# A change to a kernel

A Trainium2 kernel in raw Bass. Each change is traced through the code before it is run; then its result is given, and at the end why.

## The inputs

From the reference program:

~~~python
kernel_name = 'mk_recurrent_d1_jaxref_r8_fd75f4'
~~~

The reference program's inputs, by name, type and shape:

~~~text
L0_attn_hidden: float32 [2, 1024, 128]
L0_attn_norm1_w: float32 [128]
L0_attn_norm2_w: float32 [128]
L0_attn_g_wq: float32 [128, 128]
L0_attn_g_kv_down: float32 [128, 32]
L0_attn_g_k_up: float32 [32, 32]
L0_attn_g_v_up: float32 [32, 32]
L0_attn_g_wo: float32 [128, 128]
L0_attn_l_wq: float32 [128, 128]
L0_attn_l_wk: float32 [128, 32]
L0_attn_l_wv: float32 [128, 32]
L0_attn_l_wo: float32 [128, 128]
L0_ffn_router_weight: float32 [8, 128]
L0_ffn_router_bias: float32 [8]
L0_ffn_gate_up_proj: float32 [8, 512, 128]
L0_ffn_gate_up_proj_bias: float32 [8, 512]
L0_ffn_down_proj: float32 [8, 128, 256]
L0_ffn_down_proj_bias: float32 [8, 128]
~~~

## The kernel

This version passes the check below. Parts that the changes do not touch are left out, as marked.

~~~python
import math
import concourse.bass as bass
from concourse import mybir
from contextlib import ExitStack
B, S, D = 2, 1024, 128
T = S // 128
H, KVH, HD = 16, 4, 8
J = H // KVH
WIN = 32
E, I = 8, 256
TOPK = 4
LIMIT, ALPHA = 7.0, 1.702
LN_EPS, RMS_EPS = 1e-5, 1e-6
# ... lines 14 to 19 stand in the diff
MAGIC = float(0x5F3759DF)
ROOT = 64.0 / 9.0
CH = 512
NCH = S // CH
IT = I // 128
WSCALE = 32.0
FAR = 32768.0
ACC = WSCALE * WSCALE
SILU_MAX = ALPHA * LIMIT / (1.0 + math.exp(-ALPHA * LIMIT))
HU = NCH * E * IT
DOWN_LAG = 3
FIRST_LOCAL, SECOND_LOCAL = 14, 72
PAIR_HALVES = 14
UNITS = [(b, t, kt) for b in range(B) for t in range(T) for kt in [t] + list(range(t))]
NU, NG = len(UNITS), len(UNITS) // B
ENDS = {u: UNITS[u][0] * T + UNITS[u][1] for u in range(NU) if u + 1 == NU or UNITS[u + 1][:2] != UNITS[u][:2]}
KEPT_BUSY = 8
LAG = 2
CLEARED, BANDED = (12, 17, 19, 23), 25
TURNS = {}
for end, tile in sorted(ENDS.items()):
    TURNS[max([end + 4] + [step + 2 * LAG + 1 for step in TURNS])] = tile
STAGES = [(b, ph) for ph in ("g", "l") for b in range(B)]
BETWEEN = range(1, 6)
HT = T // 2
HH = HT * HEADS
BLK = S // WIN
# ... lines 47 to 58 stand in the diff
NGUW = E
def schedule():
    def spread(main, side):
        out, at = [], 0
        for i, m in enumerate(main):
            to = (i + 1) * len(side) // len(main)
            out += [m] + side[at:to]
            at = to
        return out
    def Q(qh, first="stats", last="kz"):
        return [("Q", qh, k) for k in Q_STEPS[Q_STEPS.index(first):Q_STEPS.index(last) + 1]]
    def R(b, first="compare", last="wT1"):
        return [("R", b, k) for k in R_STEPS[R_STEPS.index(first):R_STEPS.index(last) + 1]]
    def G(lo, hi):
        return [("G", u) for u in range(lo, hi)]
    steps = []
# ... lines 75 to 81 stand in the diff
        for i, group in enumerate(groups):
            between[at + i] += group
# ... lines 84 to 90 stand in the diff
    taken = {0, 1, 5}
    for u, (b, t, kt) in enumerate(UNITS):
        tensor[max(u - 1, 0)] += 86 if t == kt else 0
    for end in ENDS:
        vector[end + 2] += 69
    for turn in TURNS:
        for i, (pe_load, dve_load) in enumerate(((45, 55), (11, 29), (30, 29))):
            tensor[turn + LAG * i] += pe_load
            vector[turn + LAG * i] += dve_load
    def room(items, at):
        used = {}
        for step in items:
            k = step[-1]
            while k in TENSOR_LOAD and (at in taken or tensor[at] + TENSOR_LOAD[k] > TENSOR_ROOM) or vector[at] + VECTOR_LOAD[k] > VECTOR_ROOM:
                at += 1
            if k in TENSOR_LOAD:
                taken.add(at)
            tensor[at] += TENSOR_LOAD.get(k, 0)
            vector[at] += VECTOR_LOAD[k]
            between[at].append(step)
            used[k] = at
            at += 2 if k == "norm" else 1
        return used
# ... lines 114 to 120 stand in the diff
            between[body["copies"] + 3] += Q(qh, "kz")
        free, emptied = body["project1"] + 1, body["rotate"]
        if qh in (3, 5):
            room(R(qh // 4, "wT0"), body["project1"] + 4)
    room(Q(6, "stats", "norm"), 65)
    for b, at in ((0, 8), (1, 36)):
        room(R(b, "compare", "weigh"), at)
    for u in range(NU + 2):
        steps += [("G", u)] + sorted(between[u], key=lambda step: step[-1] in TENSOR_LOAD)
    halves = 2 * (B * HU + DOWN_LAG)
    beside = [[] for _ in range(halves)]
    tail = [[("G", u)] + between[u] for u in range(NU + 2, max(TURNS) + 2 * LAG + 1)]
    for i, group in enumerate(tail):
        beside[1 + i * FIRST_LOCAL // len(tail)] += group
    for i, step in enumerate(Q(6, "xT", "kz") + Q(7)):
        beside[3 + 2 * i].append(step)
    for r in range(NPAIRS):
# ... lines 138 to 142 left out
        beside[at + 8].append(("L", r, "turn"))
        beside[at + 11].append(("L", r, "turn back"))
# ... lines 145 to 151 left out
    for n in range(B * HU + DOWN_LAG):
        for half in range(2):
            steps += [("F", n, half)] + beside[2 * n + half]
    steps += [("Y", B * NCH - 1, 0), ("Y", B * NCH - 1, 1), ("O", B * NCH - 1)]
    return steps
def gated_attention_moe_kernel(nc, hidden, n1, n2, g_wq, g_kvd, g_ku, g_vu, g_wo, l_wq, l_wk, l_wv, l_wo,
# ... lines 158 to 160 left out
    ACT = mybir.ActivationFunctionType
    AXX = mybir.AxisListType.X
    SCHEDULE = schedule()
    ctx = ExitStack()
    with ctx:
        def sb(name, shape, dt=fp32):
            return ctx.enter_context(nc.sbuf_tensor(name, shape, dt))
        def sem(name):
            return ctx.enter_context(nc.semaphore(name))
        k32 = sb("k32", [128, c32.shape[1]])
        ident = k32[:, 0:128]
        earlier = k32[:, 128:192]
        rope = {"g": k32[:, 192:320], "l": k32[:, 320:448]}
        on = sb("on", [128, 2, 128])
        wq_in = {"g": on[:, 0, :], "l": on[:, 1, :]}
        wkv_in = sb("wkv_in", [128, 2 * KVH * HD])
        kvd = sb("kvd", [128, 32])
# ... lines 178 to 187 stand in the diff
        guh = sb("guh", [128, 4 * E, 128], fp16)
        gul = sb("gul", [128, 4 * E, 128], fp16)
        dnT = sb("dnT", [128, 2 * E, D])
        dnb = sb("dnb", [E, D])
        xs = sb("xs", [128, B, T, D])
        x = sb("x", [128, B, T, D])
        xT = sb("xT", [128, HT * 128])
        xh = sb("xh", [128, B, S], fp16)
        xl = sb("xl", [128, B, S], fp16)
        xsq = sb("xsq", [128, HT, D])
        wide = xsq[:, 0:2, :].rearrange("p a b -> p (a b)")[:, 0:128 + WIN]
        stats = sb("stats", [128, HT, 6])
        mv = sb("mv", [128, HT, 2])
        rs = sb("rs", [128, 2, 4, HT])
        ntmp = sb("ntmp", [128, 2, HH])
        qk = sb("qk", [128, HH, HD])
        rot = sb("rot", [128, HH, HD])
# ... lines 205 to 214 left out
        P = sb("P", [128, 4, KVH * 512])
        vb = sb("vb", [128, B, BLK, KVH * VW])
        far = sb("far", [128, 128], fp16)
# ... lines 218 to 221 left out
        lg = sb("lg", [128, B, T, E])
# ... lines 223 to 238 left out
        ps = ctx.enter_context(nc.psum_tensor("ps", [128, 4096], fp32))
        def bank(i, n=1):
            return ps[:, i * 512:(i + n) * 512]
        PAIR = [bank(0, 2), bank(2, 2), bank(4, 2)]
        OB = bank(6)
        SIDE = bank(7)
        TURN = bank(3)
        LS = [bank(0), bank(1)]
        LO = bank(2)
        LOH = KVH * VW
        RING = [bank(4), bank(5), bank(6)]
        Y = bank(7)
        def local_p(lt):
            n = lt % 4
            at = (n % 2) * 4 * J * QW
            return P[:, n // 2, at:at + 4 * J * QW].rearrange("p (a j q) -> p a j q", a=4, j=J)
        def chain_bank(step):
# ... lines 256 to 263 stand in the diff
        s_gw = [sem(f"gate_up_weights_loaded_{i}") for i in range(E // 2)]
        s_ffn = sem("ffn_inputs_loaded")
        s_zero = sem("pads_written")
        s_band = sem("local_mask_written")
        s_vz = sem("v_blocks_cleared")
        s_vb = [sem(f"v_blocks_loaded_{b}") for b in range(B)]
        s_pw = sem("prep_product")
        s_pe_ = sem("prep_evacuated")
        s_tp = sem("ffn_weight_transposed")
        s_te = sem("ffn_weight_hi_written")
        s_tl = sem("ffn_weight_lo_written")
        s_x = [sem(f"x_loaded_{i}") for i in range(2 * B)]
        s_link = sem("vector_step")
        s_plink = sem("pool_step")
        s_xn = sem("normed")
        s_xtp = sem("x_transposed")
        s_xts = sem("xT_written")
        s_xh = sem("x_hi_written")
        s_xl = sem("x_lo_written")
        s_prj = sem("projected")
        s_pev = sem("projection_evacuated")
        s_sq = sem("squares_done")
        s_cos = sem("rope_cos_done")
        s_sin = sem("rope_sin_done")
        s_rot = sem("rotated")
# ... lines 289 to 295 stand in the diff
        s_cw = sem("combine_done")
        s_wtp = sem("combine_transposed")
        s_wts = sem("wT_written")
        s_wst = sem("combine_stored")
        s_wb = [sem(f"combine_broadcast_{i}") for i in range(2)]
        s_sc = sem("scores_done")
        s_ex = sem("exp_done")
        s_pv = sem("pv_done")
        s_lsc = sem("local_scores_done")
        s_lex = sem("local_exp_done")
        s_lpv = sem("local_pv_done")
        s_o = sem("o_evacuated")
        s_ot = sem("o_transposed")
        s_on = sem("o_normalised")
        s_ont = sem("on_transposed")
        s_ons = sem("onT_written")
        s_wo = sem("wo_done")
# ... lines 313 to 328 left out
        def _(sp):
# ... lines 330 to 333 left out
            for dst, src in ((kvd[:, :], g_kvd), (k32[:, :], c32), (kvu[:, 0:32], g_ku), (kvu[:, 32:64], g_vu),
                             (norm_w["g"][:, :], n1.rearrange("(p o) -> p o", o=1)), (wq_in["g"], g_wq),
                             (rw_in[:, :], r_w), (rb[:, :], r_b.rearrange("(o e) -> o e", o=1).to_broadcast([128, E]))):
                sp.dma_start(dst, src).then_inc(s_prep, 16)
# ... lines 338 to 341 left out
            for dst, src in ((gub_in[:, :], gu_b.rearrange("e (m j) -> (e m) j", j=128)), (dnb[:, :], dn_b),
                             (dn_in, dn_w.rearrange("e d i -> d e i"))):
                sp.dma_start(dst, src).then_inc(s_ffn, 16)
            for dst, src in ((norm_w["l"][:, :], n2.rearrange("(p o) -> p o", o=1)), (wo["g"][:, :], g_wo),
                             (wq_in["l"], l_wq), (wkv_in[:, 0:32], l_wk), (wkv_in[:, 32:64], l_wv), (wo["l"][:, :], l_wo)):
                sp.dma_start(dst, src).then_inc(s_att, 16)
# ... lines 348 to 357 left out
            def broadcast(g, half):
# ... lines 359 to 362 left out
                sp.dma_start(wb[:, es, :], w_dram[b, es, c * CH:(c + 1) * CH].rearrange("(o e) s -> o e s", o=1)
                             .to_broadcast([128, E // 2, CH])).then_inc(s_wb[half], 16)
            def qkv(qh, k):
                q, h = divmod(qh, 2)
                b, ph = STAGES[q]
                if k == "turn":
# ... lines 369 to 375 left out
                if k == "kz" and ph == "l":
# ... lines 377 to 384 left out
            def router(b, k):
                if k == "wT1":
# ... lines 387 to 404 left out
            steps = {"Q": qkv, "R": router, "F": ffn, "O": result}
            for kind, *args in SCHEDULE:
                if kind in steps:
                    steps[kind](*args)
            sp.wait_ge(s_st, B * NCH * 16)
        @block.tensor
        def _(pe):
# ... lines 412 to 415 left out
            side_read = [(s_pe_, 6)]
            def side_bank(read, count):
                pe.wait_ge(*side_read[0])
                side_read[0] = (read, count)
# ... lines 420 to 428 left out
            nc.tensor.transpose(SIDE[0:32, 0:128], kvd[:, :], ident).then_inc(s_pw, 1)
            nc.tensor.transpose(SIDE[:, 192:192 + E], rw_in[:, :], ident[0:E, 0:E]).then_inc(s_pw, 1)
            def first_weights():
                pe.wait_ge(s_pe_, 2)
                nc.tensor.matmul(SIDE[:, 128:192], kvdT[:, :], kvu[:, :], start=True, stop=True).then_inc(s_pw, 1)
            def weights(n):
                if n < NGUW:
                    pe.wait_ge(s_gw[n // 2], 16)
                if n == NGUW:
                    pe.wait_ge(s_ffn, 3 * 16)
                    pe.wait_ge(s_pe_, 4)
                    nc.tensor.transpose(SIDE[:, 256:256 + 4 * E], gub_in[:, :], ident[0:4 * E, 0:4 * E]).then_inc(s_pw, 1)
                if n >= NW:
                    return
                if n >= 3:
                    pe.wait_ge(s_te, n - 2)
                for i in range(4):
                    m = 4 * n + i
                    src = gu_in[:, m, :] if m < 4 * E else dn_in[:, (m - 4 * E) // IT, ((m - 4 * E) % IT) * 128:((m - 4 * E) % IT + 1) * 128]
                    last = nc.tensor.transpose(RING[n % 3][:, i * 128:(i + 1) * 128], src, ident)
                last.then_inc(s_tp, 1)
            def keep_busy(n):
                if n == 0:
# ... lines 452 to 462 stand in the diff
                    else:
                        pe.wait_ge(s_x1, b * T + (h + 1) * HT)
                    if 1 <= qh < 6:
                        side_bank(s_xts, qh + 1)
                    if qh >= 6:
                        value_bank_evacuated()
                        tokens_out[0] = qh + 1
                    for i in range(HT):
                        last = nc.tensor.transpose(XT[:, i * 128:(i + 1) * 128], x[:, b, h * HT + i, :], ident)
                    last.then_inc(s_xtp, 1)
                if k in ("project0", "project1"):
                    i = int(k[-1])
                    if i == 0:
                        pe.wait_ge(s_xts, qh + 1)
                        if qh == 0:
                            pe.wait_ge(s_pe_, 4)
                        if qh == 4:
                            pe.wait_ge(s_pe_, 7)
                    if 1 <= qh < 6:
                        side_bank(s_pev, 2 * qh + i + 1)
# ... lines 483 to 499 stand in the diff
                    if i == 0:
                        pe.wait_ge(s_cw, b + 1)
                    side_bank(s_wts, 2 * b + i + 1)
                    for j in range(HT):
                        last = nc.tensor.transpose(SIDE[0:E, j * 128:(j + 1) * 128], cw[:, i * HT + j, :], ident)
                    last.then_inc(s_wtp, 1)
            def scores(u):
                b, t, kt = UNITS[u]
                if kt == t:
# ... lines 509 to 515 stand in the diff
                banks = [PAIR[(2 * u + c // 2) % 3][:, (c % 2) * 512:(c % 2 + 1) * 512] for c in range(KVH)]
                for part in range(2):
                    if 2 * u + part > 2:
                        pe.wait_ge(s_ex, 2 * u + part - 2)
                    if kt == t:
                        queries = later[:, :].rearrange("p (o q) -> p o q", o=1).to_broadcast([128, J, 128])
                        for c in (2 * part, 2 * part + 1):
                            nc.tensor.matmul(banks[c], far[:, :], queries, start=True, stop=False)
                for c in range(KVH):
                    last = nc.tensor.matmul(banks[c], kT[32 * c:32 * c + 32, b, kt * 128:(kt + 1) * 128],
                                            qT[32 * c:32 * c + 32, b, :, t * 128:(t + 1) * 128], start=kt != t, stop=True)
                    if c % 2 == 1:
                        last.then_inc(s_sc, 1)
            def pv(u):
                b, t, kt = UNITS[u]
                p = b * T + t
                first = kt == t
                if first and p >= 1:
# ... lines 534 to 539 left out
            def o_transpose(p, at):
                if chain_bank(at) is SIDE:
                    side_bank(s_on, p + 1)
# ... lines 543 to 549 left out
            def on_transpose(p, at):
                if chain_bank(at) is SIDE:
                    side_bank(s_ons, p + 1)
# ... lines 553 to 556 left out
            def project_out(p, at):
                if chain_bank(at) is SIDE:
                    side_bank(s_x1, p + 1)
# ... lines 560 to 574 left out
            def local_scores(lt, half):
# ... lines 576 to 588 left out
                band = outside[:, :].rearrange("p (o q) -> p o q", o=1).to_broadcast([128, J, QW])
                for i in range(2):
                    nc.tensor.matmul(s[:, i * J * QW:(i + 1) * J * QW], far[:, :], band, start=True, stop=False)
# ... lines 592 to 595 left out
            def local_pv(r):
# ... lines 597 to 602 left out
                o = [LO[i * LOH:(i + 1) * LOH, :].rearrange("p (j q) -> p j q", q=128) for i in range(2)]
# ... lines 604 to 615 left out
            def local_step(r, k):
# ... lines 617 to 619 left out
                if k == "turn":
# ... lines 621 to 625 left out
                if k == "turn back":
# ... lines 627 to 635 left out
            def ffn(n, part):
# ... lines 637 to 639 left out
                def hidden(quarter, m, done):
                    if m >= 3:
                        pe.wait_ge(s_gs if (m - 3) % 2 == 0 else s_us, (m - 3) // 2 + 1)
                    for w, src in ((guh, xh), (guh, xl), (gul, xh)):
                        last = nc.tensor.matmul(RING[m % 3], w[:, 4 * e + quarter, :], src[:, b, x0:x0 + CH],
                                                start=(w, src) == (guh, xh), stop=w is gul)
# ... lines 646 to 671 left out
            def y_back(g, k):
                if k == 1:
# ... lines 674 to 676 left out
                    for i in range(CH // 128):
                        last = nc.tensor.transpose(LO[:, i * 128:(i + 1) * 128], yT[:, i * 128:(i + 1) * 128], ident)
                    last.then_inc(s_yt, 1)
            steps = {"P": first_weights, "Q": qkv, "R": router, "G": global_step, "S": local_scores, "L": local_step, "F": ffn, "Y": y_back,
                     "W": weights, "K": keep_busy}
            for kind, *args in SCHEDULE:
                if kind in steps:
                    steps[kind](*args)
        @block.scalar
        def _(act):
            def weights(n):
                if n >= NW:
                    return
                act.wait_ge(s_tp, n + 1)
                if n < NGUW:
                    nc.scalar.activation(gu_scaled[:, n, :], RING[n % 3], ACT.Copy, scale=WSCALE)
                    nc.scalar.activation(guh[:, 4 * n:4 * n + 4, :].rearrange("p a b -> p (a b)"), RING[n % 3], ACT.Copy,
                                         scale=WSCALE).then_inc(s_te, 1)
                else:
                    m = 4 * (n - NGUW)
                    nc.scalar.activation(dnT[:, m:m + 4, :].rearrange("p a b -> p (a b)"), RING[n % 3], ACT.Copy,
                                         scale=1.0 / (ALPHA * ACC)).then_inc(s_te, 1)
            def qkv(qh, k):
                q, h = divmod(qh, 2)
                b, ph = STAGES[q]
                banks = q_banks(qh)
                if k == "xT":
                    if qh in BETWEEN:
                        return
# ... lines 706 to 712 stand in the diff
                    act.wait_ge(s_pev, 2)
                    nc.scalar.activation(sq[:, :, :], qk[:, :, :], ACT.Square).then_inc(s_sq, 1)
                if k == "project0" and ph == "g":
                    act.wait_ge(s_xts, qh + 1)
                    nc.scalar.activation(xh[:, b, h * HT * 128:(h + 1) * HT * 128], xT[:, :], ACT.Copy, scale=WSCALE).then_inc(s_xh, 1)
            def router(b, k):
                if k == "rank":
                    act.wait_ge(s_lx, b + 1)
                    if b > 0:
                        act.wait_ge(s_wts, 2 * b)
                    nc.scalar.activation(cw[:, :, :], lg[:, b, :, :], ACT.Exp).then_inc(s_le, 1)
            def global_step(u):
                if 0 <= u < NU:
                    for part in range(2):
                        act.wait_ge(s_sc, 2 * u + part + 1)
                        if part == 0 and u >= 4:
                            act.wait_ge(s_pv, u - 3)
                        nc.scalar.activation(P[:, u % 4, part * 1024:(part + 1) * 1024], PAIR[(2 * u + part) % 3], ACT.Exp,
# ... lines 731 to 741 left out
            def local_step(r, k):
                if k == "values":
                    act.wait_ge(s_lpv, r + 1)
                    act.wait_ge(s_ot, B * T + r - 2)
                    nc.scalar.activation(oT[:, r % 3, :], LO, ACT.Copy).then_inc(s_o, 1)
# ... lines 747 to 756 left out
            def y_back(g, k):
# ... lines 758 to 760 left out
                else:
# ... lines 762 to 767 left out
                    nc.scalar.activation(YS[c], LO, ACT.Tanh,
                                         scale=0.5).then_inc(s_yth, 1)
            steps = {"Q": qkv, "R": router, "G": global_step, "E": local_job, "L": local_step, "F": ffn, "Y": y_back, "W": weights}
            for kind, *args in SCHEDULE:
                if kind in steps:
                    steps[kind](*args)
        @block.gpsimd
        def _(pool):
# ... lines 776 to 787 left out
            def key_after_query():
                link(nc.gpsimd.memset(far[:, :], FAR))
                link(nc.gpsimd.affine_select(out=far[:, :], in_=far[:, :], compare_op=ALU.is_ge, fill=0.0, base=0,
                                             pattern=[[1, 128]], channel_multiplier=-1))
                nc.gpsimd.affine_select(out=far[:, :], in_=far[:, :], compare_op=ALU.is_ge, fill=0.0, base=0,
# ... lines 793 to 814 left out
            def qkv(qh, k):
                h, ph = qh % 2, STAGES[qh // 2][1]
                if k == "project1":
# ... lines 818 to 823 left out
                    cos = rope[ph][:, h * HT * HD:(h + 1) * HT * HD].rearrange("p (t o d) -> p t o d", t=HT, o=1) \
                        .to_broadcast([128, HT, HEADS, HD])
                    nc.gpsimd.tensor_tensor(heads(rot), heads(qk), cos, ALU.mult).then_inc(s_cos, 1)
                if k == "squares":
                    pool.wait_ge(s_cos, qh + 1)
                    pool.wait_ge(s_sin, 2 * qh + 2)
                    nc.gpsimd.tensor_tensor(rot[:, :, :], rot[:, :, :], rtmp[:, :, :], ALU.add).then_inc(s_rot, 1)
# ... lines 831 to 835 left out
            def low_weights(n):
                pool.wait_ge(s_te, n + 1)
                nc.gpsimd.tensor_tensor(gul[:, 4 * n:4 * n + 4, :].rearrange("p a b -> p (a b)"), gu_scaled[:, n, :],
                                        guh[:, 4 * n:4 * n + 4, :].rearrange("p a b -> p (a b)"), ALU.subtract).then_inc(s_tl, 1)
            steps = {"Q": qkv, "G": global_step, "V": low_weights}
            for kind, *args in SCHEDULE:
                if kind in steps:
                    steps[kind](*args)
        @block.vector
        def _(dve):
# ... lines 846 to 850 left out
            def rsqrt(y, x, n, rounds=(0, 1)):
                t0, t1 = ntmp[:, 0, 0:n], ntmp[:, 1, 0:n]
                if 0 in rounds:
                    link(nc.vector.tensor_scalar(y.bitcast(i32), x.bitcast(i32), -0.5, MAGIC, ALU.mult, ALU.add))
                    link(nc.vector.scalar_tensor_tensor(t0, y, -0.5, y, ALU.mult, ALU.mult))
                    link(nc.vector.tensor_tensor(t1, t0, x, ALU.mult))
                    link(nc.vector.scalar_tensor_tensor(y, t1, 1.5, y, ALU.add, ALU.mult))
                if 1 in rounds:
                    link(nc.vector.tensor_tensor(t0, y, y, ALU.mult))
                    link(nc.vector.tensor_tensor(t1, t0, x, ALU.mult))
                    link(nc.vector.scalar_tensor_tensor(t0, t1, -10.0 / 3.0, t1, ALU.add, ALU.mult))
                    link(nc.vector.scalar_tensor_tensor(y, t0, 5.0, y, ALU.add, ALU.mult))
            def bcast(ap, n):
                m = ap.shape[1]
                return ap.rearrange("p (m o) -> p m o", o=1).to_broadcast([128, m, n])
            def projection_weights(ph):
                return nc.vector.tensor_scalar(wproj[ph][:, 0:H * HD].rearrange("p (j c d) -> p j c d", j=J, c=KVH),
                                               wq_in[ph].rearrange("p (c j d) -> p j c d", j=J, c=KVH),
                                               norm_w[ph][:, 0:1], None, ALU.mult)
            def weights(n):
                if n == NW:
                    dve.wait_ge(s_pw, 4)
                    bT = SIDE[:, 256:256 + 4 * E].rearrange("p (e m) -> p e m", m=4)
                    nc.vector.tensor_scalar(gub[:, :, 0:IT], bT[:, :, 0:IT], ALPHA, None, ALU.mult).then_inc(s_pe_, 1)
                    nc.vector.tensor_scalar(gub[:, :, IT:2 * IT], bT[:, :, IT:2 * IT], ACC, ACC, ALU.mult, ALU.add).then_inc(s_pe_, 1)
                    dve.wait_ge(s_att, 6 * 16)
                    projection_weights("l")
                    nc.vector.tensor_scalar(wproj["l"][:, H * HD:PROJ], wkv_in[:, :], norm_w["l"][:, 0:1], None, ALU.mult) \
                        .then_inc(s_pe_, 1)
            def qkv(qh, k):
                q, h = divmod(qh, 2)
                b, ph = STAGES[q]
                banks = q_banks(qh)
                ts = range(h * HT, (h + 1) * HT)
                if k == "stats" and ph == "g":
                    dve.wait_ge(s_x[qh], 16)
                    for i, t in enumerate(ts):
                        last = nc.vector.bn_stats(stats[:, i, :], xs[:, b, t, :])
                    link(last)
                    for i in range(HT):
                        last = nc.vector.bn_aggr(mv[:, i, :], stats[:, i, :])
                    link(last)
                    link(nc.vector.tensor_scalar(rs[:, qh % 2, 2, :], mv[:, :, 1], LN_EPS, ROOT, ALU.add, ALU.mult))
                    link(nc.vector.reciprocal(rs[:, qh % 2, 3, :], rs[:, qh % 2, 2, :]))
                    link(nc.vector.tensor_tensor(rs[:, qh % 2, 3, :], rs[:, qh % 2, 3, :], mv[:, :, 1], ALU.mult))
                    link(nc.vector.tensor_scalar(rs[:, qh % 2, 3, :], rs[:, qh % 2, 3, :], ROOT * ROOT, ROOT * RMS_EPS, ALU.mult, ALU.add))
                if k == "std" and ph == "g":
                    rsqrt(rs[:, qh % 2, 0:2, :].rearrange("p a t -> p (a t)"), rs[:, qh % 2, 2:4, :].rearrange("p a t -> p (a t)"), 2 * HT)
                if k == "norm" and ph == "g":
                    for i, t in enumerate(ts):
                        last = nc.vector.tensor_scalar(x[:, b, t, :], xs[:, b, t, :], mv[:, i, 0:1], rs[:, qh % 2, 0, i:i + 1],
                                                       ALU.subtract, ALU.mult)
                    last.then_inc(s_xn, 1)
                if k == "stats" and ph == "l":
                    s4 = xsq[:, :, :]
                    xx = x[:, b, h * HT:(h + 1) * HT, :]
                    dve.wait_ge(s_x1, b * T + (h + 1) * HT)
                    dve.wait_ge(s_band, 4)
                    link(nc.vector.tensor_tensor(s4, xx, xx, ALU.mult))
                    link(nc.vector.tensor_reduce(rs[:, qh % 2, 2, :], s4, AXX, ALU.add))
                    link(nc.vector.tensor_scalar(rs[:, qh % 2, 3, :], rs[:, qh % 2, 2, :], ROOT / D, ROOT * RMS_EPS, ALU.mult, ALU.add))
                if k == "std" and ph == "l":
                    rsqrt(rs[:, qh % 2, 1, :], rs[:, qh % 2, 3, :], HT)
# ... lines 914 to 920 stand in the diff
                if k in ("project0", "project1"):
                    i = int(k[-1])
                    if qh == 0:
                        dve.wait_ge(s_zero, 5)
# ... lines 925 to 933 stand in the diff
                                            r.rearrange("p (t o q) -> p t o q", o=1, q=1).to_broadcast([128, 2, KVH, HD]), ALU.mult) \
                        .then_inc(s_pev, 1)
                if k in ("swap", "squares"):
                    w = 0 if k == "swap" else 1
                    if qh > 0 and w == 0:
                        dve.wait_ge(s_rot, qh)
                    dve.wait_ge(s_pev, 2 * qh + 2)
                    sin = rope[ph][:, (T + h * HT) * HD:(T + (h + 1) * HT) * HD].rearrange("p (t o d w) -> p t o d w", t=HT, o=1, w=2)
                    q5 = qk[:, :, :].rearrange("p (t h) (d w) -> p t h d w", t=HT, w=2)
                    r5 = rtmp[:, :, :].rearrange("p (t h) (d w) -> p t h d w", t=HT, w=2)
                    nc.vector.tensor_tensor(r5[:, :, :, :, w], q5[:, :, :, :, 1 - w],
                                            sin[:, :, :, :, w].to_broadcast([128, HT, HEADS, HD // 2]), ALU.mult).then_inc(s_sin, 1)
                if k == "squares":
                    dve.wait_ge(s_sq, qh + 1)
                    link(nc.vector.tensor_reduce(msq[:, :], sq[:, :, :], AXX, ALU.add))
                if k == "newton1":
                    c = ROOT / (QKSCALE * QKSCALE)
                    link(nc.vector.tensor_scalar(msq[:, :], msq[:, :], c / HD, c * RMS_EPS, ALU.mult, ALU.add))
                    rsqrt(rn[:, :], msq[:, :], HH, (0,))
                if k == "newton2":
                    rsqrt(rn[:, :], msq[:, :], HH, (1,))
                if k == "rotate":
                    dve.wait_ge(s_rot, qh + 1)
                    link(nc.vector.tensor_tensor(rot[:, :, :], rot[:, :, :], bcast(rn[:, :], HD), ALU.mult))
                if k == "split":
                    if qh > 0:
                        for t in range(HT):
                            dve.wait_ge(s_turn[(qh - 1) % 2 * HT + t], 16 * ((qh - 1) // 2 + 1))
                    link(nc.vector.tensor_copy(stk[:, :, 0, :], rot[:, :, :]))
                    link(nc.vector.tensor_tensor(stk[:, :, 3, :], rot[:, :, :], stk[:, :, 0, :], ALU.subtract))
                if k == "copies":
                    st = stk[:, :, :, :].rearrange("p (t h) w d -> p t h w d", t=HT)
                    for w in range(2):
                        nc.vector.tensor_copy(st[:, :, 0:H, 1 + w, :], st[:, :, 0:H, 3 * w, :])
# ... lines 968 to 979 stand in the diff
            def router(b, k):
# ... lines 981 to 987 stand in the diff
                    nc.vector.tensor_tensor(cube(gt), other, mine, ALU.is_gt)
                    link(nc.vector.tensor_tensor(cube(eq), other, mine, ALU.is_equal))
                if k == "max":
                    link(nc.vector.tensor_reduce(mx[:, 0, :], lg[:, b, :, :], AXX, ALU.max))
                    nc.vector.tensor_tensor(lg[:, b, :, :], lg[:, b, :, :], bcast(mx[:, 0, :], E), ALU.subtract).then_inc(s_lx, 1)
                if k == "rank":
                    before = earlier.rearrange("p (o e) -> p o e", o=1).to_broadcast([128, T, E * E])
                    rows = eq.rearrange("p (t e) -> p t e", t=T)
                    link(nc.vector.tensor_tensor(rows, rows, before, ALU.mult))
                    link(nc.vector.tensor_tensor(gt, gt, eq, ALU.add))
                if k == "choose":
                    link(nc.vector.tensor_reduce(rank[:, :], gt.rearrange("p (a f) -> p a f", f=E), AXX, ALU.add))
                    dve.wait_ge(s_le, b + 1)
                    cwf = cw[:, :, :].rearrange("p t e -> p (t e)")
                    link(nc.vector.scalar_tensor_tensor(cwf, rank[:, :], TOPK - 0.5, cwf, ALU.is_lt, ALU.mult))
                if k == "weigh":
                    link(nc.vector.tensor_reduce(mx[:, 0, :], cw[:, :, :], AXX, ALU.add))
                    link(nc.vector.reciprocal(mx[:, 1, :], mx[:, 0, :]))
                    nc.vector.tensor_tensor(cw[:, :, :], cw[:, :, :], bcast(mx[:, 1, :], E), ALU.mult).then_inc(s_cw, 1)
                if k in ("wT0", "wT1"):
                    i = int(k[-1])
                    dve.wait_ge(s_wtp, 2 * b + i + 1)
                    nc.vector.tensor_copy(wT[:, b, i * HT * 128:(i + 1) * HT * 128], SIDE[0:E, :]).then_inc(s_wts, 1)
            def o_normalise(p, at):
# ... lines 1012 to 1014 left out
                nc.vector.tensor_tensor(on[:, p % 2, :].rearrange("p (c j d) -> p j c d", c=KVH, j=J), o[:, :, :, 0:HD],
                                        rec[:, p % 2, :].rearrange("p (j c o) -> p j c o", j=J, o=1).to_broadcast([128, J, KVH, HD]),
# ... lines 1017 to 1020 left out
            def residual(p, at):
                dve.wait_ge(s_wo, p + 1)
                xt = x[:, p // T, p % T, :]
                nc.vector.tensor_tensor(xt, chain_bank(at)[:, 128:256], xt, ALU.add).then_inc(s_x1, 1)
# ... lines 1025 to 1035 left out
            def local_step(r, k):
                p = B * T + r
                b, t0 = divmod(2 * r, T)
                if k == "turn":
# ... lines 1040 to 1042 left out
                    for i in range(2):
                        last = nc.vector.tensor_tensor(on[:, i, :].rearrange("p (c j d) -> p j c d", c=KVH, j=J), o[:, :, i, :, 0:HD],
                                                       rec[:, i, :].rearrange("p (j c o) -> p j c o", j=J, o=1).to_broadcast([128, J, KVH, HD]),
                                                       ALU.mult)
                    last.then_inc(s_on, 1)
                if k == "turn back":
                    dve.wait_ge(s_ont, p + 1)
                    nc.vector.tensor_copy(onT[:, :, :].rearrange("p a b -> p (a b)"), TURN[:, 0:256]).then_inc(s_ons, 1)
                if k == "project":
                    dve.wait_ge(s_wo, p + 1)
                    xt = x[:, b, t0:t0 + 2, :].rearrange("p a d -> p (a d)")
                    nc.vector.tensor_tensor(xt, TURN[:, 256:512], xt, ALU.add).then_inc(s_x1, 1)
            def ffn(n, part):
                if n < B * HU and part == 1:
# ... lines 1057 to 1062 left out
                    nc.vector.tensor_scalar(up[:, n % 4, :], RING[(2 * n + 1) % 3], gub[:, e, IT + i:IT + i + 1], ACC * (1.0 + LIMIT),
                                            ALU.add, ALU.min).then_inc(s_us, 1)
# ... lines 1065 to 1072 left out
                    dve.wait_ge(s_gw_, m + 1)
                    dve.wait_ge(s_us, m + 1)
                    nc.vector.scalar_tensor_tensor(up[:, m % 4, :], up[:, m % 4, :], ACC * (1.0 - LIMIT), a, ALU.max, ALU.mult).then_inc(s_a, 1)
            def y_back(g, k):
                if k == 1:
                    c = g % NCH
                    dve.wait_ge(s_yth, g + 1)
                    y = YS[c]
                    nc.vector.scalar_tensor_tensor(y, y, 1.0, LO, ALU.add, ALU.mult).then_inc(s_yd, 1)
            def result(g):
                b, c = divmod(g, NCH)
                ts = slice(c * CH // 128, (c + 1) * CH // 128)
                part = lambda a: a.rearrange("p t d -> p (t d)")
                y = YS[c]
                dve.wait_ge(s_x1, B * T + (b * T + (c + 1) * CH // 128) // 2)
                dve.wait_ge(s_yd, g + 1)
                link(nc.vector.scalar_tensor_tensor(y, y, 0.5, part(x[:, b, ts, :]), ALU.mult, ALU.mult))
                nc.vector.tensor_tensor(y, y, part(xs[:, b, ts, :]), ALU.add).then_inc(s_out, 1)
# ... lines 1091 to 1097 stand in the diff
            steps = {"P": first_weights, "Q": qkv, "R": router, "G": global_step, "L": local_step, "F": ffn, "Y": y_back,
                     "W": weights, "O": result}
            for kind, *args in SCHEDULE:
                if kind in steps:
                    steps[kind](*args)
_INS = ["L0_attn_hidden", "L0_attn_norm1_w", "L0_attn_norm2_w", "L0_attn_g_wq", "L0_attn_g_kv_down", "L0_attn_g_k_up",
        "L0_attn_g_v_up", "L0_attn_g_wo", "L0_attn_l_wq", "L0_attn_l_wk", "L0_attn_l_wv", "L0_attn_l_wo",
        "L0_ffn_router_weight", "L0_ffn_router_bias", "L0_ffn_gate_up_proj", "L0_ffn_gate_up_proj_bias",
        "L0_ffn_down_proj", "L0_ffn_down_proj_bias"]
def _constants():
    import numpy as np
    f = np.float32
    parts = [np.eye(128, dtype=f), np.tile(np.tril(np.ones((E, E), f), -1).reshape(1, -1), (128, 1))]
    for base in (1000000.0, 10000.0):
        inv = (f(1.0) / f(base) ** (np.arange(0, HD, 2, dtype=f) / f(HD))).astype(f)
        ang = np.arange(S, dtype=f)[:, None] * inv[None, :]
        cos, sin = np.cos(ang), np.sin(ang)
# ... lines 1115 to 1132 left out
~~~

## The check

Each version is built for the chip and then run in the instruction-level simulator with its race detector on. The run must end, and the outputs must be finite and agree with the reference within bounds. A version can fail by a data race, a semaphore race, a deadlock, NaN or inf, wrong values, a read of memory that it has not written, or a refusal by the build. The simulator fills memory that was never written with NaN and refuses most reads of bytes that still belong to an earlier tile. The race detector takes semaphore waits and drains, with what follows from them, as order. Queue order serves between TensorE's matmuls and transposes, except in the row-tile case below; on another engine it does not order a compute instruction's write after an earlier compute instruction's read, whatever the distance. It also counts as data races, when nothing orders them, two engines on one PSUM bank and 32-partition quadrant, reads included; two matmuls from different row tiles of one tiling mode into one bank and quadrant; and two Pool instructions in which different Q7 cores both read or both write the same 16 partitions, the cores being counted from each operand's start partition. A wait on an engine's compute instruction covers its earlier compute instructions. Most reads of SBUF or PSUM bytes last written under another tensor's name are refused, padding included.

## Change 1, to the kernel above

~~~diff
--- before.py
+++ after.py
@@ -14,6 +14,7 @@
 HEADS = H + KVH
 QK = HEADS * HD
 PROJ = QK + KVH * HD
+COLUMNS = {"g": PROJ + E, "l": PROJ}
 PARTS = 4
 QKSCALE = 64.0
 EXP_SCALE = 1.0 / (QKSCALE * QKSCALE * HD ** 0.5)
@@ -47,12 +48,12 @@
 QW = 2 * WIN
 VW = 16
 NPAIRS = B * T // 2
-Q_STEPS = ("stats", "std", "norm", "xT", "project0", "project1", "logits", "swap", "squares", "newton1",
+Q_STEPS = ("stats", "std", "norm", "xT", "project0", "project1", "low", "swap", "squares", "newton1",
            "newton2", "rotate", "split", "copies", "turn", "kz")
 R_STEPS = ("compare", "max", "rank", "choose", "weigh", "wT0", "wT1")
-TENSOR_LOAD = {"xT": 45, "project0": 76, "project1": 76, "logits": 40, "wT0": 45, "wT1": 45}
+TENSOR_LOAD = {"xT": 45, "project0": 76, "project1": 76, "wT0": 45, "wT1": 45}
 VECTOR_LOAD = {"stats": 150, "std": 130, "norm": 111, "xT": 69, "project0": 70, "project1": 70, "swap": 50, "squares": 130,
-               "logits": 90, "newton1": 120, "newton2": 100, "rotate": 82, "split": 132, "copies": 95,
+               "low": 70, "newton1": 120, "newton2": 100, "rotate": 82, "split": 132, "copies": 95,
                "compare": 125, "max": 45, "rank": 125, "choose": 90, "weigh": 90, "wT0": 69, "wT1": 69}
 TENSOR_ROOM, VECTOR_ROOM = 110, 215
 NW = (4 * E + 2 * E) // 4
@@ -75,7 +76,7 @@
     weights = [("W", n) for n in range(NW + 1)]
     lows = [("V", n) for n in range(NGUW)]
     steps += Q(0, "stats", "std") + Q(0, "norm", "xT") + [("P",)] + Q(1, "stats", "stats") + Q(0, "project0", "project1")
-    steps += spread(Q(0, "swap", "squares") + Q(0, "logits", "logits") + Q(0, "newton1", "rotate"), weights[:NW])
+    steps += spread(Q(0, "swap", "squares") + Q(0, "newton1", "rotate"), weights[:NW])
     steps += Q(0, "split", "turn") + Q(1, "std", "norm") + weights[NW:] + [("K", n) for n in range(KEPT_BUSY)] + [("G", -1)] + Q(1, "xT", "xT")
     between = [[] for _ in range(max(TURNS) + 2 * LAG + 1)]
     def place(at, groups):
@@ -84,7 +85,7 @@
     def one_by_one(items):
         return [[item] for item in items]
     place(0, [Q(1, "project0", "project0"), Q(1, "project1", "project1"), Q(1, "swap", "squares"), Q(1, "newton1", "newton2"),
-              Q(1, "rotate", "rotate"), Q(1, "split", "split") + Q(1, "logits", "logits"), Q(1, "copies", "turn")])
+              Q(1, "rotate", "rotate"), Q(1, "split", "split") + Q(1, "low", "low"), Q(1, "copies", "turn")])
     for i, low in enumerate(lows):
         place(12 + 3 * i, [[low]])
     tensor, vector = [0] * len(between), [0] * len(between)
@@ -114,7 +115,7 @@
     free, emptied = 7, 0
     for qh, earliest in ((2, 7), (3, 7), (4, 29), (5, 45)):
         head = room(Q(qh, "stats", "norm"), max(free, earliest))
-        body = room(Q(qh, "xT", "project1") + (Q(qh, "logits", "logits") if qh < 4 else []) + Q(qh, "swap", "copies"),
+        body = room(Q(qh, "xT", "project1") + (Q(qh, "low", "low") if qh < 4 else []) + Q(qh, "swap", "copies"),
                     max(head["norm"] + 2, emptied, 39 if qh == 4 else 0))
         between[body["copies"]] += Q(qh, "turn", "turn")
         if qh >= 4:
@@ -178,10 +179,9 @@
         kvdT = sb("kvdT", [32, 128])
         kvu = sb("kvu", [32, 2 * KVH * HD])
         norm_w = {"g": sb("n1w", [128, 1]), "l": sb("n2w", [128, 1])}
-        wproj = {"g": sb("wproj_g", [128, PROJ]), "l": sb("wproj_l", [128, PROJ])}
+        wproj = {"g": sb("wproj_g", [128, PROJ + E]), "l": sb("wproj_l", [128, PROJ])}
         wo = {"g": sb("wo_g", [128, D]), "l": sb("wo_l", [128, D])}
         rw_in = sb("rw_in", [E, D])
-        rwT = sb("rwT", [128, E])
         rb = sb("rb", [128, E])
         gub_in = sb("gub_in", [4 * E, 128])
         gub = sb("gub", [128, E, 2 * IT])
@@ -256,8 +256,8 @@
             return SIDE if step < NU + 2 else TURN
         def q_banks(qh):
             if qh == 0:
-                return [bank(0), bank(1), bank(2), bank(3)]
-            return [SIDE if qh < 6 else LO] * 4
+                return [bank(0), bank(1), bank(2)]
+            return [SIDE if qh < 6 else LO] * 3
         w_dram = nc.dram_tensor("combine_rows", [B, E, S], fp32, kind="Internal").ap()
         s_prep = sem("projection_weights_loaded")
         s_att = sem("attn_weights_loaded")
@@ -289,7 +289,6 @@
         s_stk = sem("parts_stacked")
         s_turn = [sem(f"parts_transposed_{t}") for t in range(T)]
         s_kz = sem("k_blocks_written")
-        s_lg = sem("logits_done")
         s_lgs = sem("logits_written")
         s_lx = sem("logits_shifted")
         s_le = sem("logits_exp")
@@ -452,11 +451,11 @@
                     pe.wait_ge(s_te, 1)
                     pe.wait_ge(s_zero, 7)
                     pe.wait_ge(s_pev, 2)
-                nc.tensor.matmul(PAIR[0][:, 512:1024], far[:, :], guh[:, 0:4, :], start=True, stop=True)
+                nc.tensor.matmul(PAIR[0][:, 0:512], far[:, :], guh[:, 0:4, :], start=True, stop=True)
             def qkv(qh, k):
                 q, h = divmod(qh, 2)
                 b, ph = STAGES[q]
-                XT, PR0, PR1, LG = q_banks(qh)
+                XT, PR0, PR1 = q_banks(qh)
                 if k == "xT":
                     if ph == "g":
                         pe.wait_ge(s_xn, qh + 1)
@@ -483,17 +482,11 @@
                     if qh >= 6:
                         value_bank_evacuated()
                         heads_out[0] = 2 * qh + i + 1
+                    n = COLUMNS[ph]
                     for j in range(2):
-                        last = nc.tensor.matmul((PR0, PR1)[i][:, j * PROJ:(j + 1) * PROJ], xT[:, (2 * i + j) * 128:(2 * i + j + 1) * 128],
+                        last = nc.tensor.matmul((PR0, PR1)[i][:, j * n:(j + 1) * n], xT[:, (2 * i + j) * 128:(2 * i + j + 1) * 128],
                                                 wproj[ph][:, :], start=True, stop=True)
                     last.then_inc(s_prj, 1)
-                if k == "logits" and ph == "g":
-                    if qh > 0:
-                        side_bank(s_lgs, qh + 1)
-                    for i in range(HT):
-                        last = nc.tensor.matmul(LG[:, i * E:(i + 1) * E], xT[:, i * 128:(i + 1) * 128], rwT[:, :],
-                                                start=True, stop=True)
-                    last.then_inc(s_lg, 1)
             def router(b, k):
                 if k in ("wT0", "wT1"):
                     i = int(k[-1])
@@ -509,7 +502,7 @@
                     pe.wait_ge(s_turn[t], 16 * (b + 1))
                 if u == 0:
                     pe.wait_ge(s_pev, 2)
-                    pe.wait_ge(s_lgs, 1)
+                    pe.wait_ge(s_lgs, 2)
                     pe.wait_ge(s_zero, 7)
                 if u == 1:
                     pe.wait_ge(s_te, NW)
@@ -706,7 +699,6 @@
                     act.wait_ge(s_xtp, qh + 1)
                     if qh > 0:
                         act.wait_ge(s_prj, 2 * qh)
-                        act.wait_ge(s_lg, min(qh, 2 * B))
                         act.wait_ge(s_xl, min(qh, 2 * B))
                     nc.scalar.activation(xT[:, :], banks[0], ACT.Copy).then_inc(s_xts, 1)
                 if k == "project1" and qh == 0:
@@ -914,7 +906,6 @@
                 if k == "xT" and qh in BETWEEN:
                     dve.wait_ge(s_xtp, qh + 1)
                     dve.wait_ge(s_prj, 2 * qh)
-                    dve.wait_ge(s_lg, min(qh, 2 * B))
                     dve.wait_ge(s_xh, min(qh, 2 * B))
                     dve.wait_ge(s_xl, min(qh, 2 * B))
                     nc.vector.tensor_copy(xT[:, :], banks[0]).then_inc(s_xts, 1)
@@ -925,9 +916,13 @@
                     if ph == "l" and h == 0:
                         dve.wait_ge(s_pv, (b + 1) * NG)
                     dve.wait_ge(s_prj, 2 * qh + i + 1)
-                    src = banks[1 + i][:, 0:2 * PROJ].rearrange("p (t n) -> p t n", t=2)
+                    n = COLUMNS[ph]
+                    src = banks[1 + i][:, 0:2 * n].rearrange("p (t n) -> p t n", t=2)
                     r = rs[:, qh % 2, 1, 2 * i:2 * i + 2]
                     t = h * HT + 2 * i
+                    if ph == "g" and qh > 0:
+                        nc.vector.tensor_tensor(lg[:, b, t:t + 2, :], src[:, :, PROJ:n],
+                                                rb[:, :].rearrange("p (o e) -> p o e", o=1).to_broadcast([128, 2, E]), ALU.add).then_inc(s_lgs, 1)
                     nc.vector.tensor_tensor(qk[:, 2 * i * HEADS:(2 * i + 2) * HEADS, :].rearrange("p (t a) d -> p t (a d)", t=2),
                                             src[:, :, 0:QK], bcast(r, QK), ALU.mult)
                     nc.vector.tensor_tensor(v[:, b, t:t + 2, :, 0:HD], src[:, :, QK:PROJ].rearrange("p t (c d) -> p t c d", c=KVH),
@@ -968,12 +963,12 @@
                         last = nc.vector.tensor_copy(st[:, :, H:HEADS, 1 + w, :], st[:, :, H:HEADS, 3 - 3 * w, :])
                     last.then_inc(s_stk, 1)
                 if ph == "g":
-                    if k == ("turn" if qh == 0 else "logits"):
-                        dve.wait_ge(s_lg, qh + 1)
-                        rbb = rb[:, :].rearrange("p (o e) -> p o e", o=1).to_broadcast([128, HT, E])
-                        nc.vector.tensor_tensor(lg[:, b, h * HT:(h + 1) * HT, :], banks[3][:, 0:HT * E].rearrange("p (t e) -> p t e", e=E),
-                                                rbb, ALU.add).then_inc(s_lgs, 1)
-                    if k == ("turn" if qh == 0 else "logits"):
+                    if k == "turn" and qh == 0:
+                        src = ps[:, 512:1536].rearrange("p (a n) -> p a n", a=2)[:, :, 0:2 * COLUMNS["g"]].rearrange("p a (t n) -> p a t n", t=2)
+                        rbb = rb[:, :].rearrange("p (o q e) -> p o q e", o=1, q=1).to_broadcast([128, 2, 2, E])
+                        nc.vector.tensor_tensor(lg[:, 0, 0:HT, :].rearrange("p (a t) e -> p a t e", a=2), src[:, :, :, PROJ:PROJ + E], rbb,
+                                                ALU.add).then_inc(s_lgs, 2)
+                    if k == ("turn" if qh == 0 else "low"):
                         dve.wait_ge(s_xh, qh + 1)
                         at = slice(h * HT * 128, (h + 1) * HT * 128)
                         nc.vector.scalar_tensor_tensor(xl[:, b, at], xT[:, :], WSCALE, xh[:, b, at], ALU.mult, ALU.subtract).then_inc(s_xl, 1)
@@ -981,7 +976,7 @@
                 lgf = lg[:, b, :, :].rearrange("p t e -> p (t e)")
                 gt, eq = pair_gt[:, :], pair_eq[:, :]
                 if k == "compare":
-                    dve.wait_ge(s_lgs, 2 * b + 2)
+                    dve.wait_ge(s_lgs, 4 * b + 4)
                     mine = bcast(lgf, E).rearrange("p (t e) f -> p t e f", t=T)
                     other = lg[:, b, :, :].rearrange("p t (o e) -> p t o e", o=1).to_broadcast([128, T, E, E])
                     cube = lambda a: a.rearrange("p (t e f) -> p t e f", t=T, e=E)
@@ -1091,7 +1086,7 @@
             def first_weights():
                 dve.wait_ge(s_pw, 2)
                 nc.vector.tensor_copy(kvdT[:, :], SIDE[0:32, 0:128]).then_inc(s_pe_, 1)
-                nc.vector.tensor_copy(rwT[:, :], SIDE[:, 192:192 + E]).then_inc(s_pe_, 1)
+                nc.vector.tensor_copy(wproj["g"][:, PROJ:PROJ + E], SIDE[:, 192:192 + E]).then_inc(s_pe_, 1)
                 projection_weights("g").then_inc(s_pe_, 1)
                 dve.wait_ge(s_pw, 3)
                 nc.vector.tensor_scalar(wproj["g"][:, H * HD:PROJ], SIDE[:, 128:192], norm_w["g"][:, 0:1], None, ALU.mult).then_inc(s_pe_, 1)
~~~

### Trace

1. Hunks in order.
- `COLUMNS` is new: g is PROJ + E, l is PROJ. With HEADS 20, QK 160 and PROJ 192, that is 200 and 192.
- `Q_STEPS`, `TENSOR_LOAD` and `VECTOR_LOAD`: step "logits" becomes "low", with no tensor load and a vector load of 70. Prologue, `place` and `room` calls follow.
- `wproj["g"]` grows to 200 columns and `rwT` goes.
- `q_banks` returns three banks.
- `s_lg` goes.
- `keep_busy` writes bank 0 instead of bank 1.
- PE projection uses n columns per token tile and the logits matmuls go. scores(0) waits `s_lgs` 2.
- ACT and DVE xT copies lose the `s_lg` wait.
- DVE project steps write `lg` for qh > 0. For qh 0 the write comes at "turn", from banks 1 and 2, with an increment of 2.
- compare waits 4b + 4. `first_weights` copies the router weights into `wproj["g"][:, 192:200]`.

2. Who writes the 200 columns before the first matmul? The copy fills 192:200, `projection_weights("g")` fills 0:128, and the last tensor_scalar fills 128:192. PE at qh 0 has `pe.wait_ge(s_pe_, 4)`, and the four DVE increments cover all three ranges. Bytes and names agree. SBUF trades 32 bytes per partition for 32.

3. Are the logits mathematically the same? The old product was xT against unscaled rwT, plus rb. The new columns are unscaled too, and the `lg` write applies neither `r` nor the norm weight. Tile i has tokens 2i and 2i+1 at columns 0:200 and 200:400, under the 512-column bank limit. `src[:, :, PROJ:n]` is 192:200 of each. For qh 3, i=1: b=1, h=1, t=4+2=6, so `lg[:, 1, 6:8]`. Correct.

4. The qh 0 view: `ps[:, 512:1536]` is banks 1 and 2, cut to a=2, n=512, then 0:400 as t=2, n=200, columns 192:200. Free dims are 2, 2, 8 with steps 512, 200, 1: three, which the 3-D form of tensor_tensor holds. The output is `lg[:, 0, 0:4]` in order (a t). There is one PSUM input, and rb is in SBUF. The Trainium skill says trn2 can read several banks with one instruction. Legal.

5. Does anything overwrite banks 1 and 2 before that read? The RING is banks 4, 5, 6 and SIDE is 7. `keep_busy` formerly wrote `PAIR[0][:, 512:1024]`, bank 1, and now writes 0:512, bank 0. scores(0) writes PAIR[0] and PAIR[1], banks 0 to 3, after `pe.wait_ge(s_lgs, 2)`. That value comes only from the turn instruction, so both banks are free by then.

6. Is bank 0 free for `keep_busy`? It held XT of qh 0, and its reader is the ACT copy that raises `s_xts`. PE waited for `s_xts` 1 in project0, earlier on its own queue. No DVE instruction reads bank 0, since qh 0 is not in BETWEEN. The following scores matmul starts with start=True on the same engine.

7. SIDE for qh 1 to 5. PE registers `side_bank(s_pev, 2 * qh + i + 1)`. DVE reads SIDE for `lg`, then qk, then v, and only v raises `s_pev`. A wait on that instruction covers the earlier DVE reads, so the added read sits inside the guarded interval.

8. Removed `s_lg` waits protected xT against the logits matmuls. Those are gone; the projections are covered by `s_prj` 2·qh. ACT's reader is covered by `s_xh` and DVE's by `s_xl`; for ACT at qh 6, min(6, 4) = 4 equals the four `xl` writes, at "turn" for qh 0 and at "low" for qh 1 to 3. The evacuation of qh 0 no longer waits on `s_lg`, but DVE passed `s_prj` 2 in project1.

9. `s_lgs` counts: qh 0 turn gives 2, qh 1 gives 3 and 4, qh 2 gives 5 and 6, qh 3 gives 7 and 8. compare b=0 waits 4, b=1 waits 8. All increments come from DVE in one order, and Q(1, project0) is scheduled after Q(0, turn), so scores(0) cannot be met by another increment. Is an increment of 2 legal on a compute instruction? The skill overview gives 1 as the compute increment. No printed line shows a builder check on this, so some risk stays.

10. Does the altered greedy schedule put a consumer before its producer? By hand with turns at 4, 9, 14, 19, 24, 29, 34, 39:
- qh 2: stats 8, std 9, norm 10, xT 12, project0 13, project1 15 (14 has tensor 131), low 16, swap 17, squares 18, newton 19 and 20, rotate 21, split 22, copies 23.
- qh 3: stats 17, std 24, norm 25, xT 28, project0 30, project1 31, low 32, swap 33, squares 34, newton 35 and 36, rotate 37, split 39, copies 40.
- R(0) wT0 from 35: steps 35 to 41 fail on tensor or vector room, so 42, then wT1 43.
- R(0): compare 12, max 13, rank 14, choose 15, weigh 20. Weigh is before wT0 at 42.

11. R(1) from 36. choose(1) needs ACT's Exp, which waits `s_wts` 2 from wT1(0) at 43. If choose(1) landed earlier, DVE would hang. Compare needs 125: vector loads at 36 to 40 are 129, 151, 98, 187, 164, all too high. qh 4 puts stats at 41 (179) and std at 42 (199); 43 holds 167 and 44 holds 166. Compare therefore lands at 45, choose after it, past 43. Its `s_lgs` 8 was met at step 31.

12. Other order: b=1 scores from u=36 need qh 2's turn (step 23); unit 46 needs qh 3's (step 40). xT of qh 3 at 28 follows low of qh 2 at 16. For qh 1, low is at 5, ahead of qh 2's xT at 12. In Q(6) and Q(7), "low" is an idle step because of `if ph == "g"`.

13. Is low's read of xT ordered after DVE's own write of it at qh 1 to 3? It waits `s_xh` qh+1, and ACT waited `s_xts` before that, so the chain closes. rb is read no earlier than before, first at qh 0's turn.

14. Weighing: no data fault appears. The riskiest new access is the late read of banks 1 and 2 at qh 0's turn, closed by `pe.wait_ge(s_lgs, 2)` and by `keep_busy` moving to bank 0. Remaining doubt lies with the increment of 2 and with unprinted lines. The forecast is a pass.

Verdict before the run: it passes the check (chance of passing: 88 in 100).

### Result

The version passed the check.

## Why change 1 passed

A near version failed with a data race:

~~~text
PsumBankConflict: PSUM bank conflict (core 0): PE WRITE(ps) and the earlier DVE READ(ps) both use PSUM bank 1, partitions 0-31, and nothing orders them: the earlier instruction is DVE instruction #64 and engine PE is only synchronized with DVE instructions through #44.
Prior Instruction I-3620 : DVE TensorTensor out=[dt.float32@lg_set:[[128, 128], [1, 32]]] in=[dt.float32@ps_set+704:[[4096, 128], [512, 2], [200, 2], [1, 8]], dt.float32@rb_set:[[8, 128], [0, 2], [0, 2], [1, 8]]] op=AluOpType.add  update:S[logits_written]+=2
[cut]
~~~

From that version to this one:

~~~diff
--- before.py
+++ after.py
@@ -452,5 +452,5 @@
                     pe.wait_ge(s_zero, 7)
                     pe.wait_ge(s_pev, 2)
-                nc.tensor.matmul(PAIR[0][:, 512:1024], far[:, :], guh[:, 0:4, :], start=True, stop=True)
+                nc.tensor.matmul(PAIR[0][:, 0:512], far[:, :], guh[:, 0:4, :], start=True, stop=True)
             def qkv(qh, k):
                 q, h = divmod(qh, 2)
~~~

The most fragile place is the prologue at stage 0. The router logits used to sit in bank 3. Now they sit in columns 192:200 of each token block in banks 1 and 2, and DVE does not read them until `if k == "turn" and qh == 0:`. The first evacuations, which raise `s_pev` to 2, therefore no longer free bank 1.

`keep_busy` waits only on `s_te`, `s_zero` and `pe.wait_ge(s_pev, 2)`. In the near version it still wrote `PAIR[0][:, 512:1024]`, which is bank 1. The message names that pair: a PE write and DVE #64, reading `ps_set+704` (512 + 192) and adding 2 to `logits_written`, while PE is synchronized only through #44. #44 is likely the last evacuation counted by `s_pev`.

`PAIR[0][:, 0:512]` is bank 0. Its only reader at stage 0 is ACT's copy into xT, and PE has already waited for `s_xts` 1 in project0. Banks 1 and 2 are next written by scores(0), behind `pe.wait_ge(s_lgs, 2)`. The deciding rule is the checker's, stated in the message: two engines on one bank and quadrant need an order, even for a read. The PSUM page calls the same overlap a collision on trn2.

The trace in hindsight. The forecast was right. Steps 5 and 6 decided it: step 5 saw that `keep_busy` left bank 1 and that scores(0) waits for `s_lgs` 2, and step 6 closed bank 0 through `s_xts`. Recounted: the turns from 4 to 39, qh 2 and qh 3 placements, wT0 at 42, compare of batch 1 at 45, and the `s_lgs` totals 4 and 8 all hold. The pass settles, for this check, the doubt in step 9 about a compute increment of 2; the near version's message also prints `+=2`. No step rested on a guess about left-out lines.

To carry over. When a result moves into a PSUM bank whose reader comes later than the bank's other readers, check every later writer of that bank, filler matmuls included, for a wait that covers the last reader and not only the first.
